# A change to a kernel

A Trainium2 kernel in raw Bass. Each change is traced through the code before it is run; then its result is given, and at the end why.

## The inputs

From the reference program:

~~~python
kernel_name = 'mk_flamingo_gated_d2_seqx_r4_c77a97'
~~~

The reference program's inputs, by name, type and shape:

~~~text
x: float32 [8, 256, 1024]
ctx_4096: float32 [8, 256, 1024]
g_xattn: float32 [2]
g_ffn: float32 [2]
L0_xattn_wq: float32 [1024, 1024]
L0_xattn_wk: float32 [256, 1024]
L0_xattn_wv: float32 [256, 1024]
L0_xattn_wo: float32 [1024, 1024]
L0_xattn_ln_w: float32 [1024]
L0_ffn_W_base: float32 [1024, 1024]
L0_ffn_b_base: float32 [1024]
L0_ffn_enc0: float32 [32, 1024]
L0_ffn_enc1: float32 [8, 1024]
L0_ffn_coefs0: float32 [3, 1024, 32]
L0_ffn_coefs1: float32 [3, 1024, 8]
L0_ffn_mask0: bool [3, 1024, 32]
L0_ffn_mask1: bool [3, 1024, 8]
L1_xattn_Wq: float32 [256, 256]
L1_xattn_bq: float32 [256]
L1_xattn_Wk: float32 [256, 256]
L1_xattn_bk: float32 [256]
L1_xattn_Wv: float32 [256, 256]
L1_xattn_bv: float32 [256]
L1_xattn_proj_k: float32 [1024, 64]
L1_xattn_proj_v: float32 [1024, 64]
L1_xattn_Wm: float32 [256, 256]
L1_xattn_bm: float32 [256]
L1_ffn_weight: float32 [1024, 1024]
~~~

## The kernel

This version passes the check below. Parts that the changes do not touch are left out, as marked.

~~~python
from contextlib import ExitStack
import numpy as np
import concourse.bass as bass
from concourse import mybir
F32 = mybir.dt.float32
F32R = mybir.dt.float32r
BF16 = mybir.dt.bfloat16
U8 = mybir.dt.uint8
U32 = mybir.dt.uint32
ALU = mybir.AluOpType
ACT = mybir.ActivationFunctionType
AX_X = mybir.AxisListType.X
ABSMAX = bass.bass_isa.ReduceOp.absmax
P = 128
B, S, D = 8, 256, 1024
TT = S // P
KT = D // P
PAIRS = B // 2
# ... lines 19 to 29 left out
FP8_MAX = 448.0
HALF_N = 512
def identity(nc, ident, done):
    nc.gpsimd.memset(ident[:, :], 0.0).then_inc(done, 1)
    nc.gpsimd.wait_ge(done, 1)
    nc.gpsimd.affine_select(out=ident[:, :], in_=ident[:, :], compare_op=ALU.not_equal, fill=1.0, base=0,
# ... lines 36 to 41 stand in the diff
class Shared:
    pass
def setup_stage(nc, ctx, g_xattn, g_ffn):
    sh = Shared()
    sh.ident = ctx.enter_context(nc.sbuf_tensor("ident", [P, P], F32))
    sh.gates = ctx.enter_context(nc.sbuf_tensor("gates", [P, 4], F32))
    sh.gate_raw = ctx.enter_context(nc.sbuf_tensor("gate_raw", [P, 4], F32))
    sh.minus_half = ctx.enter_context(nc.sbuf_tensor("minus_half", [P, 4], F32))
    sh.ident_done = ctx.enter_context(nc.semaphore("ident_done"))
    sh.held = ctx.enter_context(nc.semaphore("held"))
    sh.gates_loaded = ctx.enter_context(nc.semaphore("gates_loaded"))
    with nc.Block() as block:
        @block.sync
        def _(sp):
            sp.dma_start(sh.gate_raw[:, 0:2], g_xattn.partition_broadcast(P)).then_inc(sh.gates_loaded, 16)
            sp.dma_start(sh.gate_raw[:, 2:4], g_ffn.partition_broadcast(P)).then_inc(sh.gates_loaded, 16)
        @block.gpsimd
        def _(pool):
            identity(nc, sh.ident, sh.ident_done)
            nc.gpsimd.memset(sh.minus_half[:, :], -0.5)
        @block.scalar
        def _(act):
            act.wait_ge(sh.gates_loaded, 32)
            nc.scalar.activation(sh.gates[:, :], sh.gate_raw[:, :], ACT.Tanh)
# ... lines 66 to 71 left out
        def sb(name, shape, dt=F32):
            return es.enter_context(nc.sbuf_tensor("c_" + name, shape, dt))
        sems = []
        es.callback(lambda: free_semaphores(nc, sems))
        def sem(name):
            sems.append(nc.alloc_semaphore("c_" + name))
            return sems[-1]
# ... lines 79 to 97 left out
        psT = es.enter_context(nc.psum_tensor("c_psT", [P, 2, HALF_N], F32))
# ... lines 99 to 107 left out
        psT_full = [sem(f"psT_full{p}") for p in range(2)]
# ... lines 109 to 114 left out
        block = es.enter_context(nc.Block())
# ... lines 116 to 134 left out
            def store(i):
                for u in range(2):
                    sp.wait_ge(out_act[u], 4 * i + 5)
                    sp.wait_ge(out_dve[u], 2 * i + 3)
                    for name, tile in (("k0_hi", k0_hi), ("k0_lo", k0_lo)):
                        sp.dma_start(scratch[name][bass.ds(2 * i + u, 1)].rearrange("b (a p) s -> p (b a) s", p=P),
                                     plain(tile)[:, u, :, :]).then_inc(out_stored[u], 16)
                    for name, tile in (("v0", v0), ("k1", k1), ("v1", v1)):
                        sp.dma_start(scratch[name][bass.ds(2 * i + u, 1)].rearrange("b p n -> p (b n)"),
                                     tile[:, u].rearrange("p a n -> p (a n)")).then_inc(out_stored[u], 16)
# ... lines 145 to 157 left out
        def _(pool):
            nc.gpsimd.memset(ones[:, :], 1.0).then_inc(preset, 1)
            nc.gpsimd.memset(v1[:, :, :, :], 0.0).then_inc(preset, 1)
# ... lines 161 to 301 left out
        def sb(n, shape):
            return es.enter_context(nc.sbuf_tensor(f"{name}_{n}", shape, F32))
        def sem(n):
            return es.enter_context(nc.semaphore(f"{name}_{n}"))
        self.nc, self.sh = nc, sh
        self.stats = sb("stats", [P, TT, 2, 6])
        self.moments = sb("moments", [P, TT, 2])
        self.tmp = sb("tmp", [P, 4, TT])
        self.rstd = sb("rstd", [P, TT])
# ... lines 311 to 313 left out
        self.normed = sem("normed")
# ... lines 315 to 325 left out
    STEPS, STEPS_RMS = 2, 6
    def rstd_of(self, pool, b, rms):
        nc, tmp = self.nc, self.tmp
        steps = self.STEPS_RMS if rms else self.STEPS
        var, half = self.moments[:, :, 1], self.sh.minus_half[:, 0:TT]
        done = [0]
# ... lines 332 to 349 left out
    def normalise(self, dve, b, x, out, steps):
        dve.wait_ge(self.rstd_steps, steps * b + steps)
        for t in range(TT):
            last = self.nc.vector.tensor_scalar(out[:, t, :], x[:, t, :], self.moments[:, t, 0:1],
                                                self.rstd[:, t:t + 1], ALU.subtract, ALU.mult)
        last.then_inc(self.normed, 1)
def plain(tile):
    return tile.bitcast(F32)
def attn0_stage(nc, sh, c, scratch):
# ... lines 359 to 368 left out
    with ExitStack() as es:
        def sb(name, shape, dt=F32):
            return es.enter_context(nc.sbuf_tensor("a_" + name, shape, dt))
        def sem(name):
            return es.enter_context(nc.semaphore("a_" + name))
# ... lines 374 to 394 left out
        psT = es.enter_context(nc.psum_tensor("a_psT", [P, 2, HALF_N], F32))
        psO = es.enter_context(nc.psum_tensor("a_psO", [P, 2, S], F32))
        psQ = es.enter_context(nc.psum_tensor("a_psQ", [P, HALF_N], F32))
        norm = Norm(nc, es, "a_norm", sh)
        norm.rstd_mid = sem("rstd_mid")
# ... lines 400 to 404 left out
        x_loaded = [sem(f"x_loaded{u}") for u in range(2)]
# ... lines 406 to 410 left out
        psT_full = [sem(f"psT_full{p}") for p in range(2)]
# ... lines 412 to 416 left out
        block = es.enter_context(nc.Block())
# ... lines 418 to 493 left out
            def body(i, final):
                for u in range(2):
                    b = 2 * i + u
                    for t in range(KT):
                        spread_reciprocals(b, t)
                        if t == 3 and not final:
                            norm.rstd_of(pool, b + 2, rms=True)
# ... lines 501 to 558 left out
            def transposes(b, n):
                pe.wait_ge(exp_done, UNITS * b + n + 1)
                for kt in range(TT):
                    pe.wait_ge(psT_copied[kt], UNITS * b + n + 1)
                    for j in range(JH0):
                        last = nc.tensor.transpose(psT[:, kt, j * P:(j + 1) * P],
                                                   prob[:, n % 2, j, kt * P:(kt + 1) * P], ident[:, :])
                    last.then_inc(psT_full[kt], 1)
# ... lines 567 to 691 left out
        def _(act):
# ... lines 693 to 710 left out
            def body(i, final):
                for u in range(2):
                    b = 2 * i + u
                    more = not (final and u == 1)
                    for n in range(UNITS):
                        for kt in range(TT):
# ... lines 717 to 719 left out
                            nc.scalar.copy(probT[:, n % 2, kt, :, :],
                                           psT[:, kt, :].rearrange("p (j q) -> p j q", j=JH0)).then_inc(psT_copied[kt], 1)
                        if n + 2 < UNITS:
                            exponentials(b, n + 2)
                        elif more:
                            exponentials(b + 1, n + 2 - UNITS)
# ... lines 726 to 738 stand in the diff
        oT = sb("oT", [P, 2, KT, S])
# ... lines 740 to 745 stand in the diff
        w_full, whi_ready = sem("w_full"), sem("whi_ready")
        wlo_ready = sem("wlo_ready")
        o_loaded = [sem(f"o_loaded{u}") for u in range(2)]
        x_loaded = [sem(f"x_loaded{u}") for u in range(2)]
# ... lines 750 to 755 stand in the diff
            def load_rows(rb, u):
                sp.dma_start(raw[:, u, :], c["wo"][bass.ds(rb * P, P), :]).then_inc(raw_loaded[u], 16)
            def load_batch(b, u):
                sp.dma_start(oT[:, u, :, :], scratch["o"][bass.ds(b, 1)].rearrange("b (k p) s -> p (b k) s", p=P)
# ... lines 760 to 765 stand in the diff
# ... lines 766 to 811 left out
        def _(dve):
# ... lines 813 to 824 left out
            with dve.Fori(0, PAIRS) as i:
                for u in range(2):
                    b = 2 * i + u
                    for n in range(4):
                        dve.wait_ge(ohi_ready, 4 * b + n + 1)
# ... lines 830 to 835 stand in the diff
                            dve.wait_ge(psY_full, 4 * b + 2 * t + h + 1)
                            cols = slice(h * HALF_N, (h + 1) * HALF_N)
# ... lines 838 to 843 stand in the diff
# ... lines 844 to 861 left out
def ffn0_stage(nc, sh, c, scratch):
    ident = sh.ident
    with ExitStack() as es:
        def sb(name, shape, dt=F32):
            return es.enter_context(nc.sbuf_tensor("f_" + name, shape, dt))
        def sem(name):
            return es.enter_context(nc.semaphore("f_" + name))
# ... lines 869 to 882 left out
        xn = sb("xn", [P, TT, D])
# ... lines 884 to 886 left out
        psT = es.enter_context(nc.psum_tensor("f_psT", [P, 4, HALF_N], F32))
        psY = es.enter_context(nc.psum_tensor("f_psY", [P, 4, HALF_N], F32))
        norm = Norm(nc, es, "f_norm", sh)
# ... lines 890 to 896 left out
        x_loaded = [sem(f"x_loaded{u}") for u in range(2)]
        y_stored = [sem(f"y_stored{u}") for u in range(2)]
        psT_full, xhi_ready, xlo_ready = sem("psT_full"), sem("xhi_ready"), sem("xlo_ready")
        biased, psY_full, y_ready = sem("biased"), sem("psY_full"), sem("y_ready")
        block = es.enter_context(nc.Block())
# ... lines 902 to 929 left out
            def store(i, u):
                sp.wait_ge(y_ready, 8 * i + 4 * u + 4)
                sp.dma_start(scratch["x2"][bass.ds(2 * i + u, 1)].rearrange("b (t p) d -> p (b t) d", p=P),
                             y[:, u, :, :]).then_inc(y_stored[u], 16)
# ... lines 934 to 956 left out
            def body(i, final):
                for u in range(2):
                    b = 2 * i + u
                    pool.wait_ge(norm.normed, b + 1)
                    for t in range(TT):
                        nc.gpsimd.tensor_tensor(x[:, u, t, :], x[:, u, t, :], bias[:, :], ALU.add).then_inc(biased, 1)
                    if not (final and u == 1):
                        norm.rstd_of(pool, b + 1, rms=False)
# ... lines 965 to 1078 left out
        def _(act):
# ... lines 1080 to 1091 left out
            with act.Fori(0, PAIRS) as i:
                for u in range(2):
                    b = 2 * i + u
                    for n in range(4):
# ... lines 1096 to 1102 stand in the diff
    NQ = 2 * CT1
    TILES = [(t, h) for h in range(2) for t in range(CT1)]
    Q_STEP, O_STEP = NQ - 1, NT - 1
    def use_of(b, n, last=False):
        return NT * b + n + 1 - (NQ if last and n >= O_STEP else 0)
    with ExitStack() as es:
        def sb(name, shape, dt=F32):
            return es.enter_context(nc.sbuf_tensor("b_" + name, shape, dt))
        def sem(name):
            return es.enter_context(nc.semaphore("b_" + name))
# ... lines 1113 to 1120 left out
        xn = sb("xn", [P, CT1, D])
# ... lines 1122 to 1131 left out
        recip_head = sb("recip_head", [P, 2, NH1])
# ... lines 1133 to 1143 stand in the diff
        x_loaded = [sem(f"x_loaded{u}") for u in range(2)]
        kv_loaded = [sem(f"kv_loaded{u}") for u in range(2)]
        y_stored = [sem(f"y_stored{u}") for u in range(2)]
        biased, kbd_ready = sem("biased"), sem("kbd_ready")
        psT_full = [sem(f"psT_full{p}") for p in range(2)]
        psT_copied = [sem(f"psT_copied{p}") for p in range(2)]
        psQ_full = sem("psQ_full")
        psQ_used = sem("psQ_used")
        scores_full, max_ready, shifted, exp_done = sem("scores_full"), sem("max_ready"), sem("shifted"), sem("exp_done")
        halves_ready, sums_ready, head_ready, recip_ready = (
# ... lines 1154 to 1159 stand in the diff
            def load_x(b, u):
                sp.dma_start(x[:, u, :, :], scratch["x2"][bass.ds(b, 1)].rearrange("b (t p) d -> p (b t) d", p=P)
                             ).then_inc(x_loaded[u], 16)
# ... lines 1163 to 1167 left out
            def store(b, u):
                sp.dma_start(scratch["x3"][bass.ds(b, 1)].rearrange("b (t p) d -> p (b t) d", p=P),
                             y[:, u, :, :]).then_inc(y_stored[u], 16)
# ... lines 1171 to 1176 left out
            sp.dma_start(bm[:, :], c["bm1"].rearrange("(t p) -> p t", p=P), allow_slow_non_contiguous=True
# ... lines 1178 to 1183 stand in the diff
                for u in range(2):
                    b = 2 * i + u
                    if not (first and u == 0):
# ... lines 1187 to 1189 left out
                    if not (first and u == 0):
                        sp.wait_ge(psQ_used, use_of(b, 2) + 2)
                        store(b - 1, 1 - u)
# ... lines 1193 to 1198 stand in the diff
            body(PAIRS - 1, False, True)
            sp.wait_ge(psQ_used, use_of(B - 1, O_STEP + NQ - 1, True) + 2)
            store(B - 1, 1)
            for u in range(2):
                sp.wait_ge(y_stored[u], 16 * PAIRS + 1)
        @block.gpsimd
        def _(pool):
# ... lines 1206 to 1213 left out
            def block_keys(b, i, u):
                pool.wait_ge(kv_loaded[u], 32 * i + 32)
                for t in range(CT1):
                    last = nc.gpsimd.tensor_tensor(kbd[:, u, t, :, :], mask[:, :, :],
                                                   k1[:, u, t:t + 1, :].broadcast_to([P, HT1, NK1]), ALU.mult)
                last.then_inc(kbd_ready, 1)
            norm.rstd_of(pool, 0, rms=False)
# ... lines 1221 to 1227 stand in the diff
                        pool.wait_ge(exp_done, NT * b + n + 1)
                        keys = prob[:, n % 2, :].rearrange("p (h k) -> p h k", h=NH1)
                        nc.gpsimd.tensor_tensor(halves[:, n % 2], keys[:, :, 0:NK1 // 2], keys[:, :, NK1 // 2:NK1], ALU.add
# ... lines 1231 to 1235 left out
                        if n in (1, 2):
                            t = n - 1
                            pool.wait_ge(norm.normed, b + 1)
                            hold(pool, sh)
                            pool.wait_ge(y_stored[u], 16 * i + 1)
                            hold(pool, sh)
                            nc.gpsimd.tensor_scalar(y[:, u, t, :], x[:, u, t, :], bm[:, t:t + 1], None, ALU.add
# ... lines 1243 to 1253 stand in the diff
                if m == 0:
# ... lines 1255 to 1285 left out
            def transposes(b, n):
                pe.wait_ge(exp_done, NT * b + n + 1)
                for t in range(CT1):
                    pe.wait_ge(psT_copied[t], NT * b + n + 1)
                    for j in range(4):
                        last = nc.tensor.transpose(psT[:, t, j * P:(j + 1) * P],
                                                   prob[:, n % 2, (4 * t + j) * P:(4 * t + j + 1) * P], ident[:, :])
                    last.then_inc(psT_full[t], 1)
# ... lines 1294 to 1348 left out
        def _(dve):
# ... lines 1350 to 1373 left out
            def shift(b, n):
                dve.wait_ge(max_ready, NT * b + n + 1)
                nc.vector.tensor_tensor(prob[:, n % 2, :].rearrange("p (h k) -> p h k", h=NH1),
                                        psS[:, n % 2, :].rearrange("p (h k) -> p h k", h=NH1),
                                        maxes[:, n % 2, :].unsqueeze(2).broadcast_to([P, NH1, NK1]),
                                        ALU.subtract).then_inc(shifted, 1)
# ... lines 1380 to 1384 left out
            def normalise_o(b, u, n):
                dve.wait_ge(recipT_ready, NT * b + n + 1)
                nc.vector.tensor_tensor(o[:, u, :, n * P:(n + 1) * P], psO[:, 0, :, :], recipT[:, :, :], ALU.mult
                                        ).then_inc(o_ready, 1)
            def add_output(use, u, t, h):
                dve.wait_ge(psQ_full, use + 1)
# ... lines 1391 to 1396 stand in the diff
            def body(i, first, final):
                for u in range(2):
# ... lines 1399 to 1401 left out
                    for n in range(NT):
# ... lines 1403 to 1413 left out
                        elif more:
                            shift(b + 1, n + 2 - NT)
                        if n:
# ... lines 1417 to 1422 stand in the diff
                            dve.wait_ge(psQ_full, use_of(b, O_STEP - 1) + 1)
                            norm.normalise(dve, b + 2, x[:, u], xn, norm.STEPS)
# ... lines 1425 to 1428 left out
            body(PAIRS - 1, False, True)
# ... lines 1430 to 1435 stand in the diff
                act.sem_inc(psT_copied[p], 1)
# ... lines 1437 to 1451 left out
            def body(i, first, final):
                for u in range(2):
                    b = 2 * i + u
                    more = not (final and u == 1)
                    for n in range(NT):
# ... lines 1457 to 1464 left out
                        elif not (first and u == 0):
                            copy_reciprocals(b - 1, NT - 1)
                        if n + 2 < NT:
# ... lines 1468 to 1667 stand in the diff
          "mask1": "L0_ffn_mask1", "Wq1": "L1_xattn_Wq", "bq1": "L1_xattn_bq", "Wk1": "L1_xattn_Wk", "bk1": "L1_xattn_bk",
          "Wv1": "L1_xattn_Wv", "bv1": "L1_xattn_bv", "proj_k": "L1_xattn_proj_k", "proj_v": "L1_xattn_proj_v",
          "Wm1": "L1_xattn_Wm", "bm1": "L1_xattn_bm", "weight": "L1_ffn_weight", "g_xattn": "g_xattn", "g_ffn": "g_ffn"}
def build(nc, a, out):
    scratch = {}
    for name in ("k0_hi", "k0_lo"):
        scratch[name] = nc.dram_tensor("scratch_" + name, [B, KV0, S], F32).ap()
    scratch["o"] = nc.dram_tensor("scratch_o", [B, D, S], F32).ap()
    for name, width in (("v0", TT * KV0), ("k1", CT1 * NK1), ("v1", S)):
        scratch[name] = nc.dram_tensor("scratch_" + name, [B, P, width], F32).ap()
    for name in ("x1", "x2", "x3"):
        scratch[name] = nc.dram_tensor("scratch_" + name, [B, S, D], F32).ap()
    with ExitStack() as es:
# ... lines 1681 to 1690 stand in the diff
    table[0] = D ** -0.5
# ... lines 1692 to 1711 left out
~~~

## The check

Each version is built for the chip and then run in the instruction-level simulator with its race detector on. The run must end, and the outputs must be finite and agree with the reference within bounds. A version can fail by a data race, a semaphore race, a deadlock, NaN or inf, wrong values, a read of memory that it has not written, or a refusal by the build. The simulator fills memory that was never written with NaN and refuses most reads of bytes that still belong to an earlier tile. The race detector takes semaphore waits and drains, with what follows from them, as order. Queue order serves between TensorE's matmuls and transposes, except in the row-tile case below; on another engine it does not order a compute instruction's write after an earlier compute instruction's read, whatever the distance. It also counts as data races, when nothing orders them, two engines on one PSUM bank and 32-partition quadrant, reads included; two matmuls from different row tiles of one tiling mode into one bank and quadrant; and two Pool instructions in which different Q7 cores both read or both write the same 16 partitions, the cores being counted from each operand's start partition. A wait on an engine's compute instruction covers its earlier compute instructions. Most reads of SBUF or PSUM bytes last written under another tensor's name are refused, padding included.

## Change 1, to the kernel above

~~~diff
--- before.py
+++ after.py
@@ -36,6 +36,47 @@
                             pattern=[[-1, P]], channel_multiplier=1).then_inc(done, 1)
 def hold(engine, sh):
     engine.sem_inc(sh.held, 1)
+FP8_SHIFT = 2.0 ** 20
+FP8_LEAST_MAGIC = 1.5 * FP8_SHIFT * 2.0 ** -6
+EXPONENT_BITS, HALF_BIT = 0x7F800000, 0x00400000
+class Quant:
+    def __init__(self, nc, es):
+        def sb(name, shape, dt=F32):
+            return es.enter_context(nc.sbuf_tensor("z_" + name, shape, dt))
+        self.w_max = sb("w_max", [P, KT])
+        self.part_max = sb("part_max", [P, 2])
+        self.all_max = sb("all_max", [P, 2])
+        self.scale = sb("scale", [P, 2])
+        self.inverse = sb("inverse", [P, 2])
+        self.row_max = sb("row_max", [P, B, TT])
+        self.mean = sb("mean", [P, B, TT])
+        self.rstd = sb("rstd", [P, B, TT])
+        self.steps = es.enter_context(nc.semaphore("z_steps"))
+        self.all_done = es.enter_context(nc.semaphore("z_all_done"))
+        self.part_done = es.enter_context(nc.semaphore("z_part_done"))
+        self.w_shift = sb("w_shift", [P, 1])
+        self.sb = sb
+    def scale_of(self, nc, dve, m, done):
+        dve.wait_ge(self.all_done, done)
+        at = 3 * (done - 1)
+        nc.vector.tensor_scalar(self.all_max[:, m:m + 1], self.all_max[:, m:m + 1], 1e-12, None, ALU.max
+                                ).then_inc(self.steps, 1)
+        dve.wait_ge(self.steps, at + 1)
+        nc.vector.reciprocal(self.scale[:, m:m + 1], self.all_max[:, m:m + 1]).then_inc(self.steps, 1)
+        dve.wait_ge(self.steps, at + 2)
+        nc.vector.tensor_scalar(self.scale[:, m:m + 1], self.scale[:, m:m + 1], FP8_MAX, None, ALU.mult
+                                ).then_inc(self.steps, 1)
+        dve.wait_ge(self.steps, at + 3)
+        return nc.vector.reciprocal(self.inverse[:, m:m + 1], self.scale[:, m:m + 1])
+def fp8_magic(nc, magic, shifted):
+    return nc.vector.tensor_scalar(magic.bitcast(U32), shifted.bitcast(U32), EXPONENT_BITS, HALF_BIT,
+                                   ALU.bitwise_and, ALU.bitwise_or)
+def fp8_add_magic(nc, total, magic, scaled):
+    return nc.vector.scalar_tensor_tensor(total, magic, FP8_LEAST_MAGIC, scaled, op0=ALU.max, op1=ALU.add)
+def fp8_minus_rounded(nc, rounded, magic, total):
+    return nc.vector.scalar_tensor_tensor(rounded, magic, FP8_LEAST_MAGIC, total, op0=ALU.max, op1=ALU.subtract)
+def fp8_clip(nc, rounded):
+    return nc.vector.tensor_scalar(rounded, rounded, FP8_MAX, -FP8_MAX, ALU.min, ALU.max)
 def free_semaphores(nc, sems):
     nc.clear_and_free_semaphores(sems)
     nc.all_engine_barrier()
@@ -726,13 +767,16 @@
             with act.Fori(0, PAIRS - 1) as i:
                 body(i, False)
             body(PAIRS - 1, True)
-def proj0_stage(nc, sh, c, scratch):
+def proj0_stage(nc, sh, c, scratch, quant):
     ident = sh.ident
     with ExitStack() as es:
+        sems = []
+        es.callback(lambda: free_semaphores(nc, sems))
         def sb(name, shape, dt=F32):
             return es.enter_context(nc.sbuf_tensor("p_" + name, shape, dt))
         def sem(name):
-            return es.enter_context(nc.semaphore("p_" + name))
+            sems.append(nc.alloc_semaphore("p_" + name))
+            return sems[-1]
         w_hi = sb("w_hi", [P, KT, D], F32R)
         w_lo = sb("w_lo", [P, KT, D], F32R)
         raw = sb("raw", [P, 2, D])
@@ -740,6 +784,7 @@
         o_hi = sb("o_hi", [P, KT, S], F32R)
         o_lo = sb("o_lo", [P, KT, S], F32R)
         x = sb("x", [P, 2, TT, D])
+        weight = sb("weight", [P, 2, D])
         psW = es.enter_context(nc.psum_tensor("p_psW", [P, 4, HALF_N], F32))
         psY = es.enter_context(nc.psum_tensor("p_psY", [P, 4, HALF_N], F32))
         raw_loaded = [sem(f"raw_loaded{u}") for u in range(2)]
@@ -750,6 +795,8 @@
         ohi_ready, olo_ready, psY_full = sem("ohi_ready"), sem("olo_ready"), sem("psY_full")
         x1_ready = sem("x1_ready")
         x1_stored = [sem(f"x1_stored{u}") for u in range(2)]
+        weight_loaded = [sem(f"weight_loaded{u}") for u in range(2)]
+        wmax_done = sem("wmax_done")
         block = es.enter_context(nc.Block())
         @block.sync
         def _(sp):
@@ -760,6 +807,7 @@
                              ).then_inc(o_loaded[u], 16)
                 sp.dma_start(x[:, u, :, :], c["x"][bass.ds(b, 1)].rearrange("b (t p) d -> p (b t) d", p=P)
                              ).then_inc(x_loaded[u], 16)
+                sp.dma_start(weight[:, u, :], c["weight"][bass.ds(b * P, P), :]).then_inc(weight_loaded[u], 16)
             def store_batch(i, u):
                 sp.wait_ge(x1_ready, 4 * (2 * i + u) + 8)
                 sp.dma_start(scratch["x1"][bass.ds(2 * i + u, 1)].rearrange("b (t p) d -> p (b t) d", p=P),
@@ -830,6 +878,9 @@
                         cols = slice(2 * n, 2 * n + 2)
                         nc.vector.tensor_tensor(o_lo[:, cols, :], oT[:, u, cols, :], plain(o_hi)[:, cols, :],
                                                 ALU.subtract).then_inc(olo_ready, 1)
+                    dve.wait_ge(weight_loaded[u], 16 * i + 16)
+                    nc.vector.tensor_reduce(quant.w_max[:, bass.ds(b, 1)], weight[:, u, :], AX_X, ALU.max,
+                                            apply_absolute_value=True).then_inc(wmax_done, 1)
                     dve.wait_ge(x_loaded[u], 16 * i + 16)
                     for t in range(TT):
                         for h in range(2):
@@ -838,6 +889,15 @@
                             nc.vector.scalar_tensor_tensor(x[:, u, t, cols], psY[:, 2 * t + h, :], sh.gates[:, 0:1],
                                                            x[:, u, t, cols], op0=ALU.mult, op1=ALU.add
                                                            ).then_inc(x1_ready, 1)
+            dve.wait_ge(wmax_done, B)
+            nc.vector.tensor_reduce(quant.part_max[:, 1:2], quant.w_max[:, :], AX_X, ALU.max).then_inc(quant.part_done, 1)
+            quant.scale_of(nc, dve, 1, 1)
+            nc.vector.tensor_scalar(quant.w_shift[:, :], quant.scale[:, 1:2], FP8_SHIFT, None, ALU.mult)
+        @block.gpsimd
+        def _(pool):
+            pool.wait_ge(quant.part_done, 1)
+            nc.gpsimd.partition_all_reduce(quant.all_max[:, 1:2], quant.part_max[:, 1:2], P, ABSMAX
+                                           ).then_inc(quant.all_done, 1)
         @block.scalar
         def _(act):
             with act.Fori(0, KT // 2) as i:
@@ -1096,7 +1156,7 @@
                         act.wait_ge(psT_full, 4 * b + n + 1)
                         nc.scalar.copy(xT_hi[:, u, 2 * n:2 * n + 2, :].rearrange("p k n -> p (k n)"), psT[:, n, :]
                                        ).then_inc(xhi_ready, 1)
-def attn1_stage(nc, sh, c, scratch):
+def attn1_stage(nc, sh, c, scratch, quant):
     ident = sh.ident
     NT = D // P
     WIDTH = NH1 * NK1
@@ -1133,11 +1193,18 @@
         recip = sb("recip", [P, 2, NH1, HD1])
         recipT = sb("recipT", [P, CT1, P])
         o = sb("o", [P, 2, CT1, D])
+        x3n = sb("x3n", [P, TT, D])
+        wraw = sb("wraw", [P, 2, D])
+        wscaled = sb("wscaled", [P, D])
+        wshifted = sb("wshifted", [P, D])
+        wmagic = sb("wmagic", [P, D])
+        wtotal = sb("wtotal", [P, D])
         psS = es.enter_context(nc.psum_tensor("b_psS", [P, 2, WIDTH], F32))
         psT = es.enter_context(nc.psum_tensor("b_psT", [P, 2, HALF_N], F32))
         psO = es.enter_context(nc.psum_tensor("b_psO", [P, 2, CT1, P], F32))
         psQ = es.enter_context(nc.psum_tensor("b_psQ", [P, HALF_N], F32))
         norm = Norm(nc, es, "b_norm", sh)
+        norm3 = Norm(nc, es, "b_norm3", sh)
         raw_loaded, bias_loaded, bm_gated = sem("raw_loaded"), sem("bias_loaded"), sem("bm_gated")
         consts_done, perm_done = sem("consts_done"), sem("perm_done")
         w_full, w_copied = sem("w_full"), sem("w_copied")
@@ -1154,6 +1221,8 @@
             sem("halves_ready"), sem("sums_ready"), sem("head_ready"), sem("recip_ready"))
         psO_full, recipT_ready = sem("psO_full"), sem("recipT_ready")
         o_ready = sem("o_ready")
+        wraw_loaded = [sem(f"wraw_loaded{u}") for u in range(2)]
+        w_scaled, wsteps = sem("w_scaled"), sem("wsteps")
         block = es.enter_context(nc.Block())
         @block.sync
         def _(sp):
@@ -1178,6 +1247,10 @@
                          ).then_inc(bias_loaded, 16)
             load_kv(0, 0)
             load_x(1, 1)
+            def load_weight(tile, u):
+                sp.dma_start(wraw[:, u, :], c["weight"][bass.ds(tile * P, P), :]).then_inc(wraw_loaded[u], 16)
+            for u in range(2):
+                load_weight(u, u)
             for u in range(2):
                 sp.sem_inc(y_stored[u], 1)
             def body(i, first, final):
@@ -1193,6 +1266,8 @@
                     if not final:
                         sp.wait_ge(biased, CT1 * b + CT1)
                         load_x(b + 2, u)
+                        sp.wait_ge(w_scaled, b + 1)
+                        load_weight(b + 2, u)
             body(0, True, False)
             with sp.Fori(1, PAIRS - 1) as i:
                 body(i, False, False)
@@ -1221,7 +1296,7 @@
             block_keys(0, 0, 0)
             norm.rstd_of(pool, 1, rms=False)
             pool.wait_ge(bm_gated, 1)
-            def body(i, final):
+            def body(i, first, final):
                 for u in range(2):
                     b = 2 * i + u
                     for n in range(NT):
@@ -1243,11 +1318,15 @@
                                                     ).then_inc(biased, 1)
                         if n == 3 and not (final and u == 1):
                             block_keys(b + 1, i + u, 1 - u)
-                        if n == 5 and not final:
+                        if n == 5 and not (first and u == 0):
+                            norm3.rstd_of(pool, b - 1, rms=False)
+                        if n == 6 and not final:
                             norm.rstd_of(pool, b + 2, rms=False)
-            with pool.Fori(0, PAIRS - 1) as i:
-                body(i, False)
-            body(PAIRS - 1, True)
+            body(0, True, False)
+            with pool.Fori(1, PAIRS - 1) as i:
+                body(i, False, False)
+            body(PAIRS - 1, False, True)
+            norm3.rstd_of(pool, B - 1, rms=False)
         @block.tensor
         def _(pe):
             for m in range(2):
@@ -1391,6 +1470,26 @@
                 cols = slice(h * HALF_N, (h + 1) * HALF_N)
                 nc.vector.scalar_tensor_tensor(y[:, u, t, cols], psQ[:, :], sh.gates[:, 1:2], y[:, u, t, cols],
                                                op0=ALU.mult, op1=ALU.add).then_inc(psQ_used, 1)
+            def round_weight(b, n):
+                rounded = quant.weight[:, bass.ds(b, 1), :].rearrange("p a n -> p (a n)")
+                if n == 3:
+                    dve.wait_ge(w_scaled, b + 1)
+                    fp8_magic(nc, wmagic[:, :], wshifted[:, :]).then_inc(wsteps, 1)
+                    return
+                dve.wait_ge(wsteps, 4 * b + n - 3)
+                if n == 4:
+                    fp8_add_magic(nc, wtotal[:, :], wmagic[:, :], wscaled[:, :]).then_inc(wsteps, 1)
+                elif n == 5:
+                    fp8_minus_rounded(nc, rounded, wmagic[:, :], wtotal[:, :]).then_inc(wsteps, 1)
+                else:
+                    fp8_clip(nc, rounded).then_inc(wsteps, 1)
+            def largest_x3(k):
+                dve.wait_ge(norm3.normed, k + 1)
+                at = bass.ds(k, 1)
+                nc.vector.tensor_reduce(quant.row_max[:, at, :].rearrange("p b t -> p (b t)"), x3n[:, :, :], AX_X, ALU.max,
+                                        apply_absolute_value=True)
+                nc.vector.tensor_copy(quant.mean[:, at, :].rearrange("p b t -> p (b t)"), norm3.moments[:, :, 0])
+                nc.vector.tensor_copy(quant.rstd[:, at, :].rearrange("p b t -> p (b t)"), norm3.rstd[:, :])
             for n in range(2):
                 maximum(0, n)
                 shift(0, n)
@@ -1417,6 +1516,16 @@
                             normalise_o(b, u, n - 1)
                         elif not alone:
                             normalise_o(b - 1, 1 - u, NT - 1)
+                        if 3 <= n <= 6:
+                            round_weight(b, n)
+                        if not alone:
+                            if n == 4:
+                                dve.wait_ge(psQ_used, use_of(b, Q_STEP - 1) + 2)
+                                norm3.moments_of(dve, b - 1, y[:, 1 - u])
+                            if n == 6:
+                                norm3.normalise(dve, b - 1, y[:, 1 - u], x3n, norm3.STEPS)
+                            if n == 7:
+                                largest_x3(b - 1)
                         if n == 5 and not final:
                             moments(b + 2, i + 1, u)
                         if n == NT - 1 and not final:
@@ -1430,6 +1539,10 @@
             normalise_o(B - 1, 1, NT - 1)
             for m in range(NQ):
                 add_output(use_of(B - 1, O_STEP + m, True), 1, *TILES[m])
+            dve.wait_ge(psQ_used, use_of(B - 1, O_STEP + NQ - 1, True) + 2)
+            norm3.moments_of(dve, B - 1, y[:, 1])
+            norm3.normalise(dve, B - 1, y[:, 1], x3n, norm3.STEPS)
+            largest_x3(B - 1)
         @block.scalar
         def _(act):
             for p in range(2):
@@ -1468,200 +1581,176 @@
                             exponential(b, n + 2)
                         elif more:
                             exponential(b + 1, n + 2 - NT)
+                        if n == 1:
+                            act.wait_ge(wraw_loaded[u], 16 * i + 16)
+                            nc.scalar.mul(wscaled[:, :], wraw[:, u, :], quant.scale[:, 1:2])
+                            nc.scalar.mul(wshifted[:, :], wraw[:, u, :], quant.w_shift[:, :]).then_inc(w_scaled, 1)
             body(0, True, False)
             with act.Fori(1, PAIRS - 1) as i:
                 body(i, False, False)
             body(PAIRS - 1, False, True)
             copy_reciprocals(B - 1, NT - 1)
-def ffn1_stage(nc, sh, c, scratch, out):
-    EXPONENT_BITS = 0x7F800000
-    SMALLEST_NORMAL = 2.0 ** -6
-    MAGIC = 1.5 * 2.0 ** 20
-    CHUNK = TT * D
-    WCHUNKS = KT * D // CHUNK
-    QSTEPS = 4
+def ffn1_stage(nc, sh, c, scratch, out, quant):
     with ExitStack() as es:
         def sb(name, shape, dt=F32):
             return es.enter_context(nc.sbuf_tensor("q_" + name, shape, dt))
         def sem(name):
             return es.enter_context(nc.semaphore("q_" + name))
         ident16 = sb("ident16", [P, P], BF16)
-        w = sb("w", [P, KT, D])
-        wq = sb("wq", [P, KT, D], BF16)
-        x = sb("x", [P, 2, TT, D])
-        xn = sb("xn", [P, B, TT, D])
-        row_max = sb("row_max", [P, B, TT])
-        part_max = sb("part_max", [P, 2])
-        all_max = sb("all_max", [P, 2])
-        scale = sb("scale", [P, 2])
-        inverse = sb("inverse", [P, 2])
+        x = sb("x", [P, B, TT, D])
+        factor = sb("factor", [P, B, TT])
         out_scale = sb("out_scale", [P, 1])
-        scaled = sb("scaled", [P, CHUNK])
-        magic = sb("magic", [P, CHUNK])
+        scaled = sb("scaled", [P, TT, D])
+        shifted = sb("shifted", [P, TT, D])
+        magic = sb("magic", [P, TT, D])
+        total = sb("total", [P, TT, D])
         xq = sb("xq", [P, 2, TT, D], BF16)
         xqT = sb("xqT", [P, 2, KT, S], BF16)
         y = sb("y", [P, 2, TT, D])
         psT = es.enter_context(nc.psum_tensor("q_psT", [P, 2, 2 * HALF_N], BF16))
         psY = es.enter_context(nc.psum_tensor("q_psY", [P, 4, HALF_N], F32))
-        norm = Norm(nc, es, "q_norm", sh)
-        w_loaded, ident_ready = sem("w_loaded"), sem("ident_ready")
-        x_loaded = [sem(f"x_loaded{u}") for u in range(2)]
-        again_loaded = [sem(f"again_loaded{u}") for u in range(2)]
-        max_done, part_done, all_done, scale_steps = sem("max_done"), sem("part_done"), sem("all_done"), sem("scale_steps")
-        quant_steps = sem("quant_steps")
-        quantised, psT_full, xqT_ready = sem("quantised"), sem("psT_full"), sem("xqT_ready")
-        psY_full, y_ready = sem("psY_full"), sem("y_ready")
+        ident_ready, x_loaded = sem("ident_ready"), sem("x_loaded")
+        factors_ready, out_scale_ready = sem("factors_ready"), sem("out_scale_ready")
+        quant_steps, shifted_ready, quantised = sem("quant_steps"), sem("shifted_ready"), sem("quantised")
+        psT_full = sem("psT_full")
+        xqT_ready = sem("xqT_ready")
+        psY_full = sem("psY_full")
+        y_scaled = sem("y_scaled")
+        y_ready = sem("y_ready")
         y_stored = [sem(f"y_stored{u}") for u in range(2)]
         block = es.enter_context(nc.Block())
         @block.sync
         def _(sp):
-            def load(b, u, loaded):
-                sp.dma_start(x[:, u, :, :], scratch["x3"][bass.ds(b, 1)].rearrange("b (t p) d -> p (b t) d", p=P)
-                             ).then_inc(loaded[u], 16)
             for u in range(2):
-                load(u, u, x_loaded)
-            sp.dma_start(w[:, :, :], c["weight"].rearrange("(t p) n -> p t n", p=P)).then_inc(w_loaded, 16)
-            with sp.Fori(1, PAIRS) as i:
-                for u in range(2):
-                    sp.wait_ge(norm.normed, 2 * i + u - 1)
-                    load(2 * i + u, u, x_loaded)
+                sp.sem_inc(y_stored[u], 1)
+            with sp.Fori(0, B) as b:
+                sp.dma_start(x[:, bass.ds(b, 1)].rearrange("p b t d -> p (b t) d"),
+                             scratch["x3"][bass.ds(b, 1)].rearrange("b (t p) d -> p (b t) d", p=P)).then_inc(x_loaded, 16)
+            with sp.Fori(0, PAIRS) as i:
+                for u in range(2):
+                    sp.wait_ge(y_ready, 8 * i + 4 * u + 4)
+                    sp.dma_start(out[bass.ds(2 * i + u, 1)].rearrange("b (t p) d -> p (b t) d", p=P), y[:, u, :, :]
+                                 ).then_inc(y_stored[u], 16)
             for u in range(2):
-                sp.wait_ge(norm.normed, B - 1 + u)
-                load(u, u, again_loaded)
-            def store(i, u):
-                sp.wait_ge(y_ready, 8 * i + 4 * u + 4)
-                sp.dma_start(out[bass.ds(2 * i + u, 1)].rearrange("b (t p) d -> p (b t) d", p=P), y[:, u, :, :]
-                             ).then_inc(y_stored[u], 16)
-            with sp.Fori(0, PAIRS - 1) as i:
-                for u in range(2):
-                    store(i, u)
-                    load(2 * i + 2 + u, u, again_loaded)
-            for u in range(2):
-                store(PAIRS - 1, u)
-            for u in range(2):
-                sp.wait_ge(y_stored[u], 16 * PAIRS)
+                sp.wait_ge(y_stored[u], 16 * PAIRS + 1)
         @block.gpsimd
         def _(pool):
+            pool.wait_ge(quant.part_done, 2)
+            nc.gpsimd.partition_all_reduce(quant.all_max[:, 0:1], quant.part_max[:, 0:1], P, ABSMAX
+                                           ).then_inc(quant.all_done, 1)
             nc.gpsimd.tensor_copy(ident16[:, :], sh.ident[:, :]).then_inc(ident_ready, 1)
-            pool.wait_ge(part_done, 1)
-            nc.gpsimd.partition_all_reduce(all_max[:, 1:2], part_max[:, 1:2], P, ABSMAX).then_inc(all_done, 1)
-            with pool.Fori(0, B) as b:
-                norm.rstd_of(pool, b, rms=False)
-            pool.wait_ge(part_done, 2)
-            nc.gpsimd.partition_all_reduce(all_max[:, 0:1], part_max[:, 0:1], P, ABSMAX).then_inc(all_done, 1)
+            with pool.Fori(0, PAIRS) as i:
+                for u in range(2):
+                    b = 2 * i + u
+                    for t in range(TT):
+                        for h in range(2):
+                            pool.wait_ge(y_scaled, 4 * b + 2 * t + h + 5)
+                            cols = slice(h * HALF_N, (h + 1) * HALF_N)
+                            nc.gpsimd.tensor_tensor(y[:, u, t, cols], y[:, u, t, cols],
+                                                    x[:, bass.ds(b, 1), t, cols].rearrange("p b d -> p (b d)"), ALU.add
+                                                    ).then_inc(y_ready, 1)
         @block.tensor
         def _(pe):
             pe.wait_ge(ident_ready, 1)
-            def batch(b, u, first):
-                pe.wait_ge(quantised, WCHUNKS + b + 1)
+            def transposes(b, u):
+                pe.wait_ge(quantised, b + 1)
                 for n in range(2):
-                    if not first:
-                        pe.wait_ge(xqT_ready, 2 * b + n - 1)
+                    pe.wait_ge(xqT_ready, 2 * b + n + 1)
                     for q in range(4):
                         for t in range(TT):
                             kt = 4 * n + q
                             last = nc.tensor.transpose(psT[:, n, (q * TT + t) * P:(q * TT + t + 1) * P],
                                                        xq[:, u, t, kt * P:(kt + 1) * P], ident16[:, :])
                     last.then_inc(psT_full, 1)
-                pe.wait_ge(xqT_ready, 2 * b + 2)
-                for t in range(TT):
-                    for h in range(2):
-                        if not first:
-                            pe.wait_ge(y_ready, 4 * b + 2 * t + h - 3)
-                        for kt in range(KT):
-                            last = nc.tensor.matmul(psY[:, 2 * t + h, :], xqT[:, u, kt, t * P:(t + 1) * P],
-                                                    wq[:, kt, h * HALF_N:(h + 1) * HALF_N],
-                                                    start=(kt == 0), stop=(kt == KT - 1))
-                        last.then_inc(psY_full, 1)
-            batch(0, 0, True)
-            batch(1, 1, False)
-            with pe.Fori(1, PAIRS) as i:
-                for u in range(2):
-                    batch(2 * i + u, u, False)
+            transposes(0, 0)
+            def body(i, final):
+                for u in range(2):
+                    b = 2 * i + u
+                    for t in range(TT):
+                        for h in range(2):
+                            pe.wait_ge(y_scaled, 4 * b + 2 * t + h + 1)
+                            for kt in range(KT):
+                                if t == 0 and h == 0 and kt % 4 == 0:
+                                    pe.wait_ge(xqT_ready, 2 * b + kt // 4 + 3)
+                                last = nc.tensor.matmul(psY[:, 2 * t + h, :], xqT[:, u, kt, t * P:(t + 1) * P],
+                                                        quant.weight[:, kt, h * HALF_N:(h + 1) * HALF_N],
+                                                        start=(kt == 0), stop=(kt == KT - 1))
+                            last.then_inc(psY_full, 1)
+                        if t == 0 and not (final and u == 1):
+                            transposes(b + 1, 1 - u)
+            with pe.Fori(0, PAIRS - 1) as i:
+                body(i, False)
+            body(PAIRS - 1, True)
         @block.vector
         def _(dve):
-            def link(instruction, semaphore, value):
-                instruction.then_inc(semaphore, 1)
-                dve.wait_ge(semaphore, value)
-            def scale_of(m, done):
-                dve.wait_ge(all_done, done)
-                at = 3 * (done - 1)
-                link(nc.vector.tensor_scalar(all_max[:, m:m + 1], all_max[:, m:m + 1], 1e-12, None, ALU.max),
-                     scale_steps, at + 1)
-                link(nc.vector.reciprocal(scale[:, m:m + 1], all_max[:, m:m + 1]), scale_steps, at + 2)
-                link(nc.vector.tensor_scalar(scale[:, m:m + 1], scale[:, m:m + 1], FP8_MAX, None, ALU.mult),
-                     scale_steps, at + 3)
-                nc.vector.reciprocal(inverse[:, m:m + 1], scale[:, m:m + 1])
-            def quantise(n, src, m, dst):
-                if not (isinstance(n, int) and n == 0):
-                    dve.wait_ge(quantised, n)
-                link(nc.vector.tensor_scalar(scaled[:, :], src, scale[:, m:m + 1], FP8_MAX, ALU.mult, ALU.min),
-                     quant_steps, QSTEPS * n + 1)
-                link(nc.vector.tensor_scalar(magic[:, :].bitcast(U32), scaled[:, :].bitcast(U32), EXPONENT_BITS, None,
-                                             ALU.bitwise_and), quant_steps, QSTEPS * n + 2)
-                link(nc.vector.tensor_scalar(magic[:, :], magic[:, :], SMALLEST_NORMAL, MAGIC, ALU.max, ALU.mult),
-                     quant_steps, QSTEPS * n + 3)
-                link(nc.vector.scalar_tensor_tensor(scaled[:, :], scaled[:, :], -FP8_MAX, magic[:, :],
-                                                    op0=ALU.max, op1=ALU.add), quant_steps, QSTEPS * n + 4)
-                nc.vector.tensor_tensor(dst, scaled[:, :], magic[:, :], ALU.subtract).then_inc(quantised, 1)
-            dve.wait_ge(w_loaded, 16)
-            nc.vector.tensor_reduce(part_max[:, 1:2], w[:, :, :].rearrange("p t n -> p (t n)"), AX_X, ALU.max,
-                                    apply_absolute_value=True).then_inc(part_done, 1)
-            scale_of(1, 1)
-            for n in range(WCHUNKS):
-                rows = slice(n * KT // WCHUNKS, (n + 1) * KT // WCHUNKS)
-                quantise(n, w[:, rows, :].rearrange("p t n -> p (t n)"), 1, wq[:, rows, :].rearrange("p t n -> p (t n)"))
+            nc.vector.tensor_reduce(quant.part_max[:, 0:1], quant.row_max[:, :, :].rearrange("p b t -> p (b t)"), AX_X,
+                                    ALU.max).then_inc(quant.part_done, 1)
+            quant.scale_of(nc, dve, 0, 2).then_inc(quant.steps, 1)
+            nc.vector.tensor_scalar(factor[:, :, :], quant.rstd[:, :, :], quant.scale[:, 0:1], None, ALU.mult
+                                    ).then_inc(factors_ready, 1)
+            dve.wait_ge(quant.steps, 7)
+            nc.vector.tensor_tensor(out_scale[:, :], quant.inverse[:, 0:1], quant.inverse[:, 1:2], ALU.mult
+                                    ).then_inc(quant.steps, 1)
+            dve.wait_ge(quant.steps, 8)
+            nc.vector.tensor_tensor(out_scale[:, :], out_scale[:, :], sh.gates[:, 3:4], ALU.mult).then_inc(out_scale_ready, 1)
+            dve.wait_ge(factors_ready, 1)
+            def quantise(b, u):
+                steps = 4 * TT
+                dve.wait_ge(x_loaded, 16 * b + 16)
+                for t in range(TT):
+                    rows = x[:, bass.ds(b, 1), t, :].rearrange("p b d -> p (b d)")
+                    nc.vector.tensor_scalar(scaled[:, t, :], rows,
+                                            quant.mean[:, bass.ds(b, 1), t], factor[:, bass.ds(b, 1), t],
+                                            ALU.subtract, ALU.mult).then_inc(quant_steps, 1)
+                for t in range(TT):
+                    dve.wait_ge(shifted_ready, TT * b + t + 1)
+                    fp8_magic(nc, magic[:, t, :], shifted[:, t, :]).then_inc(quant_steps, 1)
+                for t in range(TT):
+                    dve.wait_ge(quant_steps, steps * b + TT + t + 1)
+                    fp8_add_magic(nc, total[:, t, :], magic[:, t, :], scaled[:, t, :]).then_inc(quant_steps, 1)
+                dve.wait_ge(xqT_ready, 2 * b + 1)
+                for t in range(TT):
+                    dve.wait_ge(quant_steps, steps * b + 2 * TT + t + 1)
+                    fp8_minus_rounded(nc, xq[:, u, t, :], magic[:, t, :], total[:, t, :]).then_inc(quant_steps, 1)
+                dve.wait_ge(quant_steps, steps * b + 4 * TT)
+                fp8_clip(nc, xq[:, u, :, :].rearrange("p t d -> p (t d)")).then_inc(quantised, 1)
             with dve.Fori(0, PAIRS) as i:
                 for u in range(2):
-                    b = 2 * i + u
-                    dve.wait_ge(x_loaded[u], 16 * i + 16)
-                    norm.moments_of(dve, b, x[:, u])
-                    mine = xn[:, bass.ds(b, 1)].rearrange("p b t d -> p (b t) d")
-                    norm.normalise(dve, b, x[:, u], mine, norm.STEPS)
-                    dve.wait_ge(norm.normed, b + 1)
-                    nc.vector.tensor_reduce(row_max[:, bass.ds(b, 1), :].rearrange("p b t -> p (b t)"), mine, AX_X, ALU.max,
-                                            apply_absolute_value=True).then_inc(max_done, 1)
-            dve.wait_ge(max_done, B)
-            nc.vector.tensor_reduce(part_max[:, 0:1], row_max[:, :, :].rearrange("p b t -> p (b t)"), AX_X, ALU.max
-                                    ).then_inc(part_done, 1)
-            scale_of(0, 2)
-            dve.drain()
-            link(nc.vector.tensor_tensor(out_scale[:, :], inverse[:, 0:1], inverse[:, 1:2], ALU.mult), scale_steps, 7)
-            link(nc.vector.tensor_tensor(out_scale[:, :], out_scale[:, :], sh.gates[:, 3:4], ALU.mult), scale_steps, 8)
-            def quantise_batch(b, u):
-                quantise(WCHUNKS + b, xn[:, bass.ds(b, 1)].rearrange("p b t d -> p (b t d)"), 0,
-                         xq[:, u, :, :].rearrange("p t d -> p (t d)"))
-            def add_residual(b, i, u, first):
-                dve.wait_ge(again_loaded[u], 16 * i + 16)
-                if not first:
-                    dve.wait_ge(y_stored[u], 16 * i)
-                for t in range(TT):
-                    for h in range(2):
-                        dve.wait_ge(psY_full, 4 * b + 2 * t + h + 1)
-                        cols = slice(h * HALF_N, (h + 1) * HALF_N)
-                        nc.vector.scalar_tensor_tensor(y[:, u, t, cols], psY[:, 2 * t + h, :], out_scale[:, 0:1],
-                                                       x[:, u, t, cols], op0=ALU.mult, op1=ALU.add).then_inc(y_ready, 1)
-            quantise_batch(0, 0)
-            quantise_batch(1, 1)
-            add_residual(0, 0, 0, True)
-            quantise_batch(2, 0)
-            add_residual(1, 0, 1, True)
-            quantise_batch(3, 1)
-            with dve.Fori(1, PAIRS - 1) as i:
-                for u in range(2):
-                    add_residual(2 * i + u, i, u, False)
-                    quantise_batch(2 * i + u + 2, u)
-            for u in range(2):
-                add_residual(B - 2 + u, PAIRS - 1, u, False)
+                    quantise(2 * i + u, u)
         @block.scalar
         def _(act):
-            with act.Fori(0, PAIRS) as i:
+            act.sem_inc(xqT_ready, 2)
+            act.sem_inc(y_scaled, 4)
+            act.wait_ge(out_scale_ready, 1)
+            def copy_transposed(b, u):
+                for n in range(2):
+                    act.wait_ge(psT_full, 2 * b + n + 1)
+                    nc.scalar.copy(xqT[:, u, 4 * n:4 * n + 4, :].rearrange("p k n -> p (k n)"), psT[:, n, :]
+                                   ).then_inc(xqT_ready, 1)
+            def shift(b):
+                for t in range(TT):
+                    act.wait_ge(quant_steps, 4 * TT * b + t + 1)
+                    nc.scalar.mul(shifted[:, t, :], scaled[:, t, :], FP8_SHIFT).then_inc(shifted_ready, 1)
+            shift(0)
+            copy_transposed(0, 0)
+            shift(1)
+            def body(i, final):
                 for u in range(2):
                     b = 2 * i + u
-                    for n in range(2):
-                        act.wait_ge(psT_full, 2 * b + n + 1)
-                        nc.scalar.copy(xqT[:, u, 4 * n:4 * n + 4, :].rearrange("p k n -> p (k n)"), psT[:, n, :]
-                                       ).then_inc(xqT_ready, 1)
+                    for t in range(TT):
+                        for h in range(2):
+                            act.wait_ge(psY_full, 4 * b + 2 * t + h + 1)
+                            if t == 0 and h == 0:
+                                act.wait_ge(y_stored[u], 16 * i + 1)
+                            nc.scalar.mul(y[:, u, t, h * HALF_N:(h + 1) * HALF_N], psY[:, 2 * t + h, :], out_scale[:, 0:1]
+                                          ).then_inc(y_scaled, 1)
+                        if t == 0 and not (final and u == 1):
+                            copy_transposed(b + 1, 1 - u)
+                            if not final:
+                                shift(b + 2)
+            with act.Fori(0, PAIRS - 1) as i:
+                body(i, False)
+            body(PAIRS - 1, True)
 _NAMES = {"wk": "L0_xattn_wk", "wv": "L0_xattn_wv", "wq": "L0_xattn_wq", "wo": "L0_xattn_wo", "ln_w": "L0_xattn_ln_w",
           "x": "x", "ctx": "ctx_4096", "W_base": "L0_ffn_W_base", "b_base": "L0_ffn_b_base", "enc0": "L0_ffn_enc0",
           "enc1": "L0_ffn_enc1", "coefs0": "L0_ffn_coefs0", "coefs1": "L0_ffn_coefs1", "mask0": "L0_ffn_mask0",
@@ -1681,10 +1770,12 @@
         sh = setup_stage(nc, es, a["g_xattn"], a["g_ffn"])
         context_stage(nc, sh, a, scratch)
         attn0_stage(nc, sh, a, scratch)
-        proj0_stage(nc, sh, a, scratch)
+        quant = Quant(nc, es)
+        proj0_stage(nc, sh, a, scratch, quant)
         ffn0_stage(nc, sh, a, scratch)
-        attn1_stage(nc, sh, a, scratch)
-        ffn1_stage(nc, sh, a, scratch, out)
+        quant.weight = quant.sb("weight", [P, KT, D], BF16)
+        attn1_stage(nc, sh, a, scratch, quant)
+        ffn1_stage(nc, sh, a, scratch, out, quant)
 def inverse_rfft_table():
     o = np.arange(D)
     table = np.empty((D, D), np.float64)
~~~

### Trace

1. Hunks, in order.
 - `Quant` adds small SBUF tensors (`w_max`, `scale`, `row_max`, `mean`, `rstd`) and semaphores `steps`, `all_done`, `part_done`. The fp8 helpers are new.
 - proj0 takes allocated-and-freed semaphores. It gains `weight` [P,2,D], `weight_loaded[u]`, `wmax_done`, a reduce per batch, the weight scale, and a Pool block.
 - attn1 gains `x3n`, `wraw`, four [P,D] buffers, `norm3`, `wraw_loaded[u]`, `w_scaled`, `wsteps`, and peels Pool's first body.
 - ffn1 is rewritten: `x` [P,B,TT,D] on one semaphore `x_loaded`, `factor`, `shifted`, `total`; ACT evacuates psY, Pool adds the residual.
 - build creates `quant`, and `quant.weight` before attn1.

2. proj0 weight reduce. Batch b loads rows b*128 into slot u, and DVE waits `weight_loaded[u]` at 16i+16. B = 8 = KT, so columns 0..7 of `w_max` are all written, and `dve.wait_ge(wmax_done, B)` precedes their read. Is the slot overwritten too early? The reduce stands before that batch's `x1_ready` increments, which `store_batch` waits for. The caller that orders `load_batch` after it is left out.

3. `scale_of(nc, dve, 1, 1)`: at = 0, waits at 1, 2, 3 follow the three increments. `w_shift` reads `scale[:, 1:2]` after the wait for 3. In ffn1, done = 2 gives at = 3: waits 4, 5, 6; the returned reciprocal makes 7 and the first `out_scale` product 8. Both waits match. `part_done` reaches 1 then 2, `all_done` 1 then 2. The callback that frees proj0's semaphores is registered first, so it runs last, after the Block ends; the `z_` semaphores are not in that list.

4. attn1 weight path, batch b. ACT at n = 1 waits `wraw_loaded[u]` at 16i+16 and writes `wscaled`, `wshifted`. DVE at n = 3 waits `w_scaled` b+1. The steps at n = 4, 5, 6 wait `4 * b + n - 3` = 4b+1, 4b+2, 4b+3, matching the increments. May ACT overwrite `wscaled` for b+1 while DVE still reads b? Before its mul at n = 1 it issues `exponential(b, n + 2)`, which depends on the DVE shift of that batch, issued after the previous batch's n = 6. The loader refills a slot only after `sp.wait_ge(w_scaled, b + 1)`, so each `wraw_loaded[u]` has a single DMA in flight.

5. Arithmetic. `shifted` is scaled times 2^20; keeping the exponent and setting 0x00400000 gives 1.5*2^(e+20), whose ulp is 2^(e-3), the three-bit mantissa step. `fp8_minus_rounded` computes magic minus total, the negative of the rounded value. Does the sign flip the result? Weight and x are both negated, so the product keeps its sign. A value just above 448 rounds back to 448, and fp8 values are exact in bf16.

6. norm3. With NT = 8 and CT1 = 2, Q_STEP = 3. At n = 4 DVE waits `psQ_used` at 8b+5, the count the store of batch b-1 uses. It takes moments of `y[:, 1 - u]`; Pool makes rstd at n = 5; DVE normalises at n = 6 and reduces at n = 7. Pool reuses that y slot at batch b+1, n = 1, after `exp_done` 8(b+1)+2. That depends on the shift DVE issues at n = 7, behind the normalise. The unsemaphored copies of moments and rstd at n = 7 precede the add_output increments waited for at the next n = 4. For the tail, use_of(7,10,True)+2 = 65, equal to 64 uses plus a preset of 1. Pool's trailing `norm3.rstd_of(pool, B - 1, rms=False)` feeds the last normalise. No cycle appears.

7. ffn1 loads. The sync engine runs:
 `with sp.Fori(0, B) as b:` ... `.then_inc(x_loaded, 16)`
 with no wait inside. Eight 1 MiB loads, b = 0..7, can be in flight together, all on `x_loaded`. DVE runs `dve.wait_ge(x_loaded, 16 * b + 16)`: 16, 32, ... 128. Does 16 mean that batch 0 has landed? The Trainium skill's DMA page states that the increment of 16 is made of +1s from SDMA engines that finish independently, and that when two in-flight DMAs share a semaphore, the later one's early engine completions can fill the count before the earlier has landed; it wants one semaphore per in-flight slot. Trip b = 0: twelve from load 0 and four from load 1 make 16. Middle trip b = 3: 64 can include increments of loads 4..7. Only b = 7, at 128, is unambiguous, being the total.

8. Does anything else serialize the loads? The loop has no `wait_ge`; the stores come after it. DVE's scale work before `quantise` waits for Pool, not for the loads, so it gives time but no order. Issue on one queue is not completion order, as the same page says. The replaced code used `x_loaded[u]` with the refill gated by `norm.normed`, one load per semaphore in flight; that gate went with the removed block. The hazard is thus closed nowhere. It also leaves the DVE read of `x[:, bass.ds(b, 1), t, :]` unordered with its load, but the ambiguous wait comes before that read.

9. Rest of ffn1.
 - `quant_steps` takes 8 per batch; waits 8b+3+t, 8b+5+t, 8b+8 match.
 - `xqT_ready` has preset 2. The transposes wait 2b+n+1 and matmuls 2b+3, 2b+4, each met by two copies per batch. DVE's 2b+1 requires batch b-1's first copy, which ACT makes before shift(b).
 - `y_scaled` has preset 4. PE waits 4b+2t+h+1, Pool 4b+2t+h+5, both right.
 - The ACT write of `y` waits `y_stored[u]` 16i+1, with one store per slot in flight.
 - Each psY and psT bank is handed between PE and ACT by semaphore, and Pool touches only SBUF.
 - `quant.mean[:, bass.ds(b, 1), t]` and `factor` are fp32 [P,1] scalars at a register offset; the Trainium skill does not say that is refused.
 - Space in ffn1: 64+32+8+8+16+16 KiB is 144 KiB, well below the limit. attn1 grows by 48 KiB including the weight, but its total cannot be formed from the printed lines.

10. Weighing. The counts in proj0, attn1 and the ffn1 pipeline hold as printed. The shared `x_loaded` with eight loads in flight and partial waits is ambiguous on every schedule in the sense the check uses: different increments can meet the wait for 16. A data race on `x` is its consequence and ranks second; a space or semaphore-count refusal in attn1 is possible but unshown. The forecast is a semaphore race on `x_loaded`.

Verdict before the run: it fails with a semaphore race (chance of passing: 14 in 100).

### Result

The version failed with a semaphore race.

~~~text
SemaphoreRace: DVE (I-12378) waits for semaphore $217 q_x_loaded >= 16, which can be met by SP (I-11410) (incremented it to 16) and also by SP (I-11410) (incremented it to 128): on hardware the wait may pass after either.
~~~

## Trying a fix

Steps 7 and 8 already found this. The wait of DVE I-12378 on $217 `q_x_loaded >= 16` is trip b = 0 of `dve.wait_ge(x_loaded, 16 * b + 16)`; the increments to 16 and to 128 both come from SP I-11410, the looped load's first and eighth trips.

~~~diff
--- before.py
+++ after.py
@@ -1610,5 +1610,6 @@
         psT = es.enter_context(nc.psum_tensor("q_psT", [P, 2, 2 * HALF_N], BF16))
         psY = es.enter_context(nc.psum_tensor("q_psY", [P, 4, HALF_N], F32))
-        ident_ready, x_loaded = sem("ident_ready"), sem("x_loaded")
+        ident_ready = sem("ident_ready")
+        x_loaded = [sem(f"x_loaded{u}") for u in range(2)]
         factors_ready, out_scale_ready = sem("factors_ready"), sem("out_scale_ready")
         quant_steps, shifted_ready, quantised = sem("quant_steps"), sem("shifted_ready"), sem("quantised")
@@ -1624,7 +1625,13 @@
             for u in range(2):
                 sp.sem_inc(y_stored[u], 1)
-            with sp.Fori(0, B) as b:
+            def load(b, u):
                 sp.dma_start(x[:, bass.ds(b, 1)].rearrange("p b t d -> p (b t) d"),
-                             scratch["x3"][bass.ds(b, 1)].rearrange("b (t p) d -> p (b t) d", p=P)).then_inc(x_loaded, 16)
+                             scratch["x3"][bass.ds(b, 1)].rearrange("b (t p) d -> p (b t) d", p=P)).then_inc(x_loaded[u], 16)
+            for u in range(2):
+                load(u, u)
+            with sp.Fori(1, PAIRS) as i:
+                for u in range(2):
+                    sp.wait_ge(x_loaded[u], 16 * i)
+                    load(2 * i + u, u)
             with sp.Fori(0, PAIRS) as i:
                 for u in range(2):
@@ -1697,5 +1704,4 @@
             def quantise(b, u):
                 steps = 4 * TT
-                dve.wait_ge(x_loaded, 16 * b + 16)
                 for t in range(TT):
                     rows = x[:, bass.ds(b, 1), t, :].rearrange("p b d -> p (b d)")
@@ -1717,4 +1723,5 @@
             with dve.Fori(0, PAIRS) as i:
                 for u in range(2):
+                    dve.wait_ge(x_loaded[u], 16 * i + 16)
                     quantise(2 * i + u, u)
         @block.scalar
~~~

Each `x_loaded[u]` now has one load in flight: SP waits for 16i before issuing load i of that parity, so every later increment is ordered after those that DVE's wait for 16i+16 counts. The loads wait only for earlier loads, so no cycle arises. One semaphore is added and no SBUF. The remaining risk is a fault that the first one hid in the rewritten `ffn1_stage`, whose other counts match as printed, or wrong values. Chance of passing: 83 in 100.

The patched version passed the check.

The pass confirms that the shared semaphore was the fault and that nothing else in the change fails this check; the patched version was not run on a chip. The patch cures the fault and keeps all of `x` resident. It gives up part of the overlap: at most two of the eight loads are in flight, and SP reaches its stores only after the load waits. A wait in DVE for the total of 128 before the first `quantise` would also remove the ambiguity, but then no batch could start before all eight loads had landed.

## Why change 1 failed

The deciding rule is on the Trainium skill's DMA page: a completion increment is made of +1s from engines that finish independently, so while a later load that was issued without a wait for the earlier one is in flight on the same semaphore, a partial count does not prove that the earlier load has landed.

The kernel before the change kept `x_loaded[u]` and issued each refill in its loop only after `sp.wait_ge(norm.normed, 2 * i + u - 1)`. The rewrite removed both.

A chip would be exposed too: the DMA page reports stale partitions from such sharing on trn2. This kernel was not run there.

The trace in hindsight. The forecast was right: step 7 decided it, and step 8 found that the old gate went with the removed block. The read of `x` that step 8 leaves unordered with its load has the same cause, and the patched version has neither fault. The patched version also keeps the buffers and helpers of this change, so the doubts about attn1's space, a semaphore-count refusal and the register-offset scalars of `quant.mean` and `factor` are settled for the build and the check. Steps 2, 4 and 6 leaned partly on left-out lines: the caller that orders `load_batch`, the body of `exponential`, the value of CT1 and the `psQ_used` preset.

To carry over. When a rewrite gives every load its own buffer and so drops the refill gate, check whether several DMAs in flight now share one semaphore while a consumer waits for less than their total.
